# A change to a kernel

A Trainium2 kernel in raw Bass. Each change is traced through the code before it is run; then its result is given, and at the end why.

## The inputs

From the reference program:

~~~python
kernel_name = 'mk_gnn_resnorm_d4_gnn_r64_6934a2'
~~~

The reference program's inputs, by name, type and shape:

~~~text
x: float32 [100000, 64]
src: int32 [50000]
dst: int32 [50000]
edge_weight: float32 [50000]
edge_weight1: float32 [50000, 1]
L0_gnn_W0: float32 [6, 64, 128]
L0_gnn_b0: float32 [128]
L0_gnn_W1: float32 [6, 128, 64]
L0_gnn_b1: float32 [64]
L1_gnn_W_sl: float32 [64, 64]
L1_gnn_b_sl: float32 [64]
L1_gnn_W_sr: float32 [64, 64]
L1_gnn_Wg_l: float32 [64, 256]
L1_gnn_bg_l: float32 [256]
L1_gnn_Wg_r: float32 [64, 256]
L1_gnn_bg_r: float32 [256]
L1_gnn_att: float32 [4, 64]
L1_gnn_b_gat: float32 [64]
L1_gnn_gamma: float32 [64]
L1_gnn_beta: float32 [64]
L2_gnn_W: float32 [64, 64]
L2_gnn_root: float32 [64, 64]
L2_gnn_bias: float32 [64]
L3_gnn_W: float32 [64, 256]
L3_gnn_att_src: float32 [4, 64]
L3_gnn_att_dst: float32 [4, 64]
L3_gnn_bias: float32 [256]
L3_gnn_dense_w: float32 [256, 64]
L3_gnn_dense_b: float32 [64]
~~~

## The kernel

This version passes the check below. Parts that the changes do not touch are left out, as marked.

~~~python
import concourse.bass as bass
from concourse import mybir
from concourse.alu_op_type import AluOpType as ALU
from contextlib import ExitStack
F32 = mybir.dt.float32
I32 = mybir.dt.int32
ACT = mybir.ActivationFunctionType
AX = mybir.AxisListType
N = 100000
E = 50000
D = 64
HID = 128
HOPS = 5
HEADS = 4
P = 128
T = 391
C = T + 1
K8 = 8
NG = C // K8
# ... lines 20 to 24 left out
XL = D + HEADS
RING = 6
# ... lines 27 to 36 left out
        self.handle, self.base = handle, base
    def __call__(self, n):
        return self.handle, self.base + n
class Paced:
    def __init__(self, steps):
        self.steps = steps
        self.number = next(steps, None)
    def to(self, n):
        while self.number is not None and self.number < n:
            self.number = next(self.steps, None)
    def end(self):
        self.to(1 << 30)
class Staggered:
    def __init__(self, chains, apart):
        self.chains, self.apart = [Paced(c) for c in chains], apart
    def to(self, n):
        while True:
            at = [(c.number + i * self.apart, i) for i, c in enumerate(self.chains) if c.number is not None]
            if not at or min(at)[0] >= n:
                return
            c = self.chains[min(at)[1]]
            c.to(c.number + 1)
# ... lines 59 to 68 left out
def bass_gnn_resnorm(nc, x, src, dst, edge_weight, edge_weight1, W0, b0, W1, b1, W_sl, b_sl, W_sr, Wg_l, bg_l,
# ... lines 70 to 73 left out
    def sem(name, total):
        if name not in handles:
            handles[name], counted[name] = nc.alloc_semaphore(name), 0
        s = Sem(handles[name], counted[name])
        counted[name] += total
        return s
    def dram(name, shape, dt=F32):
        return nc.dram_tensor(name, shape, dt, kind="Internal").ap()
    def sb(ctx, name, shape, dt=F32):
        named[name] = named.get(name, 0) + 1
        return ctx.enter_context(nc.sbuf_tensor(f"{name}_{named[name]}", shape, dt))
    x66 = dram("x_with_place", (N * XW // 2, 2))
# ... lines 86 to 91 stand in the diff
    hh, x3 = (dram(n, (CB + RP, XL)) for n in ("h_sage", "x3"))
    srows = dram("head_sums", (RP, W4))
    hs_t = dram("source_features", (RP, D))
    PS = [stack.enter_context(nc.psum_tensor(f"bank{b}", [P, 512], F32)) for b in range(8)]
    ident = sb(stack, "ident", [P, P])
# ... lines 97 to 99 left out
    dsti = sb(stack, "dst_index", [P, C], I32)
# ... lines 101 to 118 left out
    wts = {}
    for n in ("bd_sl", "bd_sr", "bd_gmean", "bd_l2w", "bd_l2root", "bd_l3", "center", "mean"):
        wts[n] = sb(stack, n, [P, P])
# ... lines 122 to 125 left out
        wts[n] = sb(stack, n, shape)
# ... lines 127 to 129 left out
    def weights():
        chain, loaded, spread = sem("chain", 67), sem("weights_loaded", 0), sem("weights_spread", 0)
        with ExitStack() as ctx:
# ... lines 133 to 153 left out
            turned = sb(ctx, "turned", [P, P])
# ... lines 155 to 327 left out
    class Work:
        def __init__(self, ctx, tag, steps, rounds, banks, names, outs, held=None, loads=1, wide=()):
            lanes = len(banks)
            self.steps, self.rounds, self.bank, self.held = steps, rounds, banks, held
            self.mine = [sum(l in self.lanes(r) for r in range(rounds)) for l in range(lanes)]
            self.chain = [sem(f"{tag}_chain{l}", steps * n) for l, n in enumerate(self.mine)]
            self.loaded = [sem(f"{tag}_loaded{l}", 16 * loads * n) for l, n in enumerate(self.mine)]
            self.stored = [[sem(f"{tag}_stored{b}{l}", 16 * k * n) for l, n in enumerate(self.mine)]
                           for b, k in enumerate(outs)]
            self.outs = outs
            self.buf = {n: [sb(ctx, f"{tag}_{n}{l}", [P, 512]) for l in range(lanes)] for n in names}
            self.out = [[sb(ctx, f"{tag}_out{b}{l}", [P, K8 * (XL if b in wide else D)]) for l in range(lanes)]
                        for b in range(len(outs))]
        def lanes(self, r):
            n = len(self.bank)
            return range(n) if self.held is None else range(min(n, self.held - n * r))
        def at(self, r, l, n):
            return self.chain[l](r * self.steps + n)
        def n(self, r, n):
            return r * self.steps + n
        def b(self, name, l):
            return self.buf[name][l][:, :]
# ... lines 350 to 371 left out
    def unturn_sync(e, W, r, n, b, to):
        yield W.n(r, n)
        for l in W.lanes(r):
            e.wait_ge(*W.at(r, l, n))
            table, rows_ = to(l, r)
            e.dma_start(table, W.out[b][l][0:rows_, :]).then_inc(W.stored[b][l].handle, 16)
    def unturn_parts_tensor(e, W, r, n, name, w):
        yield W.n(r, n)
        for l in W.lanes(r):
            e.wait_ge(*W.at(r, l, n))
            for q in range(4):
                two = W.buf[name][l][:, q * P:(q + 1) * P]
# ... lines 384 to 386 left out
    def unturn_parts_vector(e, W, r, n, b, keep=None):
        yield W.n(r, n + 1)
        for l in W.lanes(r):
            e.wait_ge(*W.at(r, l, n + 1))
            e.wait_ge(*W.stored[b][l](16 * r * W.outs[b]))
            to = W.out[b][l][:].rearrange("p (k d) -> p k d", d=XL)
# ... lines 393 to 443 left out
            e.tensor_tensor(W.b(o, l), c, W.b("tmp", l), ALU.mult).then_inc(W.chain[l].handle, 1)
# ... lines 445 to 519 left out
            yield from turn_tensor(e, W, r, U5, piece(W, "xT"))
# ... lines 521 to 554 left out
    ring, of_first, weighted, sums = [], [], [], []
# ... lines 556 to 561 left out
    def columns(tab, g, base=0):
        return tab[base:base + RP, :].rearrange("(p c) d -> p c d", c=C)[:, g * K8:(g + 1) * K8, :]
    def in_slots(n, per):
        return [sum(per(g) for g in range(i, NG, n)) for i in range(n)]
    class Stage:
        def __init__(self, table, top, index, weight, kind, k=0):
# ... lines 568 to 579 left out
        def rows_of(self, g):
            lo = 2 if self.placed else 0
            return ring[g % RING][:, 0:tiles(g), lo:lo + D]
        def ended(self, g):
            return self.fixed(1) if g == NG - 1 else self.summed((g + 1) * K8)
    def gather(e, tab, index, into, top):
        return e.indirect_dma_start(out=into, out_offset=None, in_=tab,
                                    in_offset=bass.IndirectOffsetOnAxis(ap=index, axis=0), bounds_check=top,
                                    oob_is_err=False)
# ... lines 589 to 598 left out
    def stage_tensor(e, st, g, before):
        if g == 0 and before is not None:
            e.wait_ge(*before.fixed(1))
        n = tiles(g) * D
        e.wait_ge(*st.fed(g + 1))
        e.matmul(heads_bank[:, 0:n], ident[:], of_first[g % 2][:].rearrange("p k d -> p (k d)")[:, 0:n],
                 start=g == 0, stop=False).then_inc(st.headed.handle, 1)
    def carry_tensor(e, st, s):
        e.wait_ge(*st.summed(T))
        e.matmul(heads_bank[:, 0:D], link[:], s[:, K8 - 2, :], start=False, stop=True).then_inc(st.carried.handle, 1)
    def feed_vector(e, st, g, wd=None):
# ... lines 610 to 612 left out
        rows_ = st.rows_of(g)
# ... lines 614 to 637 left out
    def fix_vector(e, st, s):
        e.wait_ge(*st.carried(1))
        e.tensor_reduce(s[:, K8 - 1, :], heads_bank[:, :].rearrange("p (k d) -> p d k", d=D), AX.X,
                        ALU.add).then_inc(st.fixed.handle, 1)
    MEAN_LANES = 3
    MEAN_STEPS = {"h": 20, "x3": 15}
# ... lines 644 to 657 left out
    def mean_tensor(e, W, st, kind):
        n = ROWS_OUT[kind]
        for j in range(W.rounds):
            yield from turn_tensor(e, W, j, 0, piece(W, "raw1"), True)
            yield W.n(j, 2)
            e.wait_ge(*st.added(MEAN_LANES * j + W.place + 1))
# ... lines 664 to 666 left out
                yield from unturn_parts_tensor(e, W, j, n, "aT", "lpair")
# ... lines 668 to 671 left out
                yield from unturn_parts_tensor(e, W, j, n, "aT", "g3pair")
# ... lines 673 to 690 left out
    def own_tensor(e, W, r, n):
        for a in range(2):
            half, m = slice(a * D, (a + 1) * D), n + 6 * a
# ... lines 694 to 727 left out
    def own_vector(e, W, r, n):
        for a in range(2):
            yield W.n(r, n + 6 * a + 5)
            for l in W.lanes(r):
# ... lines 732 to 742 stand in the diff
    def mean_due(W, slot, part):
        return (slot + part - 1.2) * W.steps / MEAN_LANES
    def means_sync(e, lanes, kind, tab, into):
        steps = mean_steps(lambda W: mean_sync(e, W, kind, into), lanes)
        for g in range(NG):
            mean_load(e, lanes, tab, g)
            steps.to(mean_due(lanes[0], g - 1, 0))
# ... lines 750 to 752 left out
    def means_tensor(e, st, lanes, kind):
        steps = mean_steps(lambda W: mean_tensor(e, W, st, kind), lanes)
        for g in range(NG):
            if g:
                stage_tensor(e, st, g - 1, None)
            steps.to(mean_due(lanes[0], g, 0))
        stage_tensor(e, st, NG - 1, None)
        carry_tensor(e, st, sums[(NG - 1) % 3])
        steps.end()
    def means_vector(e, st, lanes, kind):
        steps = mean_steps(lambda W: mean_vector(e, W, kind), lanes)
        for g in range(NG):
            r, W = g // MEAN_LANES, lanes[g % MEAN_LANES]
# ... lines 766 to 768 left out
            paced_sums(e, st, g, sums[g % 3], sums[(g - 1) % 3], steps, mean_due(W, g, 0), mean_due(W, g, g < NG - 1))
            e.wait_ge(*st.ended(g))
            if r:
                e.wait_ge(*W.at(r - 1, 0, 3))
            e.tensor_tensor(W.buf["raw2"][0][:].rearrange("p (k d) -> p k d", k=K8), sums[g % 3][:],
                            over(rcnt[:, g * K8:(g + 1) * K8], D), ALU.mult).then_inc(st.added.handle, 1)
        steps.end()
    def main():
        with ExitStack() as ctx:
            stage_buffers(ctx)
            wd = sb(ctx, "w_times_dis", [P, C])
# ... lines 780 to 796 stand in the diff
            tails, heads, cf, cb, hr, dn, contn = (small[:, 0:2], small[:, 2:4], small[:, 5:7], small[:, 7:9],
                                                   small[:, 10:11], small[:, 11:12], small[:, 12:13])
# ... lines 799 to 801 left out
            iot = [a.bitcast(I32) for a in scratch[16:18]]
            V = {n: i + 1 for i, n in enumerate(
                "cleared floats masks tests scans links turned ends carry filled sums counts over kept rooted roots "
                "rounded".split())}
            iv = sem("index_vector", len(V))
            it, ia, counted_ = sem("index_tensor", 3), sem("index_scalar", 1), sem("index_counted", 2)
            dst_in, rest_in = sem("dst_loaded", 16 * 3), sem("edges_loaded", 16 * 5)
            dense = [Work(ctx, f"dense{l}", DENSE_STEPS, len(range(l, DB, DENSE_LANES)), [two],
                          ("in", "xT", "yT", "a", "b", "tmp"), (2, 1, 1, 1), wide=(1, 3))
                     for l, two in enumerate(((PS[0], PS[1]), (PS[2], PS[3]), (PS[5], PS[6])))]
            for l, W in enumerate(dense):
                W.place = l
            xc_put = [sem(f"xc_stored{i}", 16 * n) for i, n in enumerate(in_slots(RING, lambda g: 1))]
            xc_got = [sem(f"xc_gathered{i}", 16 * K8 * n) for i, n in enumerate(in_slots(RING, lambda g: 1))]
# ... lines 816 to 820 left out
            hops = [Stage(x66_rows, N - 1, srci, norm, "placed")]
            for k in range(2, HOPS):
# ... lines 823 to 829 stand in the diff
            y_got = [[sem(f"y_loaded{i}", 16 * n) for i, n in enumerate(in_slots(3, lambda g: 1))] for _ in ups]
            xc_in_got = [sem(f"xc_loaded{i}", 16 * n) for i, n in enumerate(in_slots(3, lambda g: 1))]
            x1v, squared, spread_, rooted = sem("x1_vector", 7 * NG), sem("squared", NG), sem("variance", NG), sem("rooted", NG)
            in_order = hops + [top] + ups
            APART = DENSE_STEPS / DENSE_LANES
            EARLY = 20
            SLOTS = (2 + len(hops)) * NG
            LATE = (len(ups) - 1) * NG
            def early(slot):
                return (slot + 1) / SLOTS * (EARLY * DENSE_STEPS + 2 * APART)
# ... lines 840 to 845 left out
            def xc_gpsimd(e):
                e.wait_ge(*dst_in(48))
# ... lines 848 to 856 stand in the diff
                    e.wait_ge(*xs_out[i](16 * len(range(i, DB, 3))))
                for t in range(T):
# ... lines 859 to 885 stand in the diff
            def conv_out(e, g):
                e.wait_ge(*conv["hidden"](2 * g + 2))
                for k in range(K8):
                    y = K8 * g + k
                    if y >= 3:
                        conv_moved_out(e, y - 3)
                    e.matmul(PS[Y_BANKS[y % 3]][:, 0:K6 * D], hid[k % 2][:, (k // 2) * P:(k // 2 + 1) * P],
# ... lines 893 to 912 stand in the diff
            def conv_out_scalar(e, g):
                e.wait_ge(*y_put[g % 2](16 * K6 * (g // 2)))
                for k in range(0, K8, 2):
                    into, of = y_columns(g, k)
                    e.wait_ge(*conv["product"](K8 * g + k + 1))
                    e.copy(into, of).then_inc(conv["out_a"].handle, 1)
            def conv_out_vector(e, g):
                e.wait_ge(*y_put[g % 2](16 * K6 * (g // 2)))
                for k in range(1, K8, 2):
                    into, of = y_columns(g, k)
# ... lines 923 to 934 stand in the diff
                    e.activation(hid[a][:, :], PS[2 + a][:, :], ACT.Identity,
                                 bias=wts["v_b0"][:, 0:1]).then_inc(conv["biased"].handle, 1)
            def conv_leak(e, g):
                for a in range(2):
                    e.wait_ge(*conv["biased"](2 * g + a + 1))
                    e.scalar_tensor_tensor(hid[a][:, :], hid[a][:, :], 0.01, hid[a][:, :], ALU.mult,
                                           ALU.max).then_inc(conv["hidden"].handle, 1)
            def x1_spread(e, g):
                e.wait_ge(*squared(g + 1))
                e.tensor_reduce(mu[g % 2][:], q_buf[g % 2], AX.X, ALU.add).then_inc(spread_.handle, 1)
            def x1_scale(e, g):
                e.wait_ge(*rooted(g + 1))
                e.wait_ge(*ups[-1].stored[g % 3](16 * (g // 3)))
                e.tensor_tensor(o_buf[g % 3], v_buf[g % 2], over(rs[g % 2][:], D), ALU.mult).then_inc(ups[-1].added.handle, 1)
            def x1_rows(e, g):
                v, m, n = v_buf[g % 2], mu[g % 2], 7 * g
                e.wait_ge(*ups[-1].ended(g))
# ... lines 952 to 955 left out
                e.tensor_tensor(v, sums[g % 3][:], y_in[g % 3], ALU.add).then_inc(x1v.handle, 1)
# ... lines 957 to 971 left out
            with nc.Block() as block:
                @block.gpsimd
                def _(e):
                    e.wait_ge(*iv(V["cleared"]))
                    e.iota(iot[0], pattern=[[1, C]], base=0, channel_multiplier=C).then_inc(counted_.handle, 1)
                    e.iota(iot[1], pattern=[[-1, C]], base=T, channel_multiplier=0).then_inc(counted_.handle, 1)
                    xc_gpsimd(e)
                    place_gpsimd(e)
# ... lines 980 to 985 stand in the diff
                                e.wait_ge(*y_put[i](16 * (HOPS + 1) * in_slots(2, lambda g: 1)[i]))
                        elif before is not None:
                            for i in range(3):
                                e.wait_ge(*before.stored[i](16 * in_slots(3, lambda g: 1)[i]))
                        stage_gpsimd(e, st)
                @block.sync
                def _(e):
                    e.wait_ge(*iv(V["cleared"]))
                    whole = lambda a: a[0:FULL * T].rearrange("(p t) -> p t", t=T)
                    rest = lambda a: row(a[FULL * T:E])
                    e.dma_start(dsti[0:FULL, 0:T], whole(dst)).then_inc(dst_in.handle, 16)
                    e.dma_start(dsti[FULL:P, 0:REST], rest(dst)).then_inc(dst_in.handle, 16)
                    e.dma_start(dsti[0:P, T:C], col(dst[0:(P - 1) * T + 1:T])).then_inc(dst_in.handle, 16)
# ... lines 999 to 1018 left out
                    for g in range(NG):
                        for b in (2 * g, 2 * g + 1):
                            if b + 2 < DB:
                                x_in(b + 2)
# ... lines 1023 to 1055 stand in the diff
                        e.wait_ge(*y_put[i](16 * (HOPS + 1) * in_slots(2, lambda g: 1)[i]))
                    steps = late_steps(dense_sync, e)
                    for n, st in enumerate(ups):
                        def y_load(g):
# ... lines 1060 to 1065 left out
                            e.dma_start(y_in[g % 3], columns(ytab[st.k], g)).then_inc(y_got[n][g % 3].handle, 16)
                            if st.k == 0:
                                e.dma_start(xc_in[g % 3], columns(xc, g)).then_inc(xc_in_got[g % 3].handle, 16)
                        y_load(0)
                        y_load(1)
                        for g in range(NG):
                            if g + 2 < NG:
                                y_load(g + 2)
                            if st.k:
                                e.wait_ge(*st.added(g + 1))
                                e.dma_start(columns(utab[st.k], g), o_buf[g % 3]).then_inc(st.stored[g % 3].handle, 16)
                                steps.to(late(n * NG + g - 1))
                            elif g:
                                e.wait_ge(*st.added(g))
                                e.dma_start(columns(x1, g - 1, CB), o_buf[(g - 1) % 3]).then_inc(st.stored[(g - 1) % 3].handle, 16)
                        if st.k == 0:
                            e.wait_ge(*st.added(NG))
                            e.dma_start(columns(x1, NG - 1, CB), o_buf[(NG - 1) % 3]).then_inc(st.stored[(NG - 1) % 3].handle, 16)
# ... lines 1084 to 1087 left out
                    for i in range(3):
                        e.wait_ge(*ups[-1].stored[i](16 * in_slots(3, lambda g: 1)[i]))
                @block.tensor
                def _(e):
                    e.wait_ge(*iv(V["masks"]))
                    e.matmul(PS[5][:, 0:P], ones[:], diag[:], start=True, stop=True).then_inc(it.handle, 1)
                    e.wait_ge(*iv(V["links"]))
                    e.transpose(PS[6][:, 0:P], link[:], ident[:]).then_inc(it.handle, 1)
# ... lines 1096 to 1120 stand in the diff
                    e.wait_ge(*conv["out_v"](4 * NG))
                    steps = late_steps(dense_tensor, e)
                    for n, st in enumerate(ups):
                        for g in range(NG):
                            if g:
                                stage_tensor(e, st, g - 1, ups[n - 1] if n else top)
                            if st.k:
                                steps.to(late(n * NG + g - 0.2))
                        stage_tensor(e, st, NG - 1, None)
                        carry_tensor(e, st, sums[(NG - 1) % 3])
                    steps.end()
                @block.scalar
                def _(e):
                    e.wait_ge(*iv(V["kept"]))
# ... lines 1135 to 1140 stand in the diff
                    conv_out_scalar(e, NG - 1)
                    steps = late_steps(dense_scalar, e)
                    steps.end()
                    for g in range(NG):
                        e.wait_ge(*x1v(7 * g + 7))
                        e.activation(q_buf[g % 2], v_buf[g % 2], ACT.Square).then_inc(squared.handle, 1)
# ... lines 1147 to 1151 left out
                def _(e):
                    e.memset(dsti[:], NO_NODE)
# ... lines 1154 to 1163 left out
                    e.memset(nsame[:], 0.0).then_inc(iv.handle, 1)
# ... lines 1165 to 1170 left out
                    e.tensor_copy(irest, iot[1]).then_inc(iv.handle, 1)
                    e.wait_ge(*iv(V["floats"]))
# ... lines 1173 to 1178 left out
                    e.tensor_scalar(diag[:], ident[:], d[:, 0:1], None, ALU.mult).then_inc(iv.handle, 1)
                    e.wait_ge(*iv(V["masks"]))
# ... lines 1181 to 1183 left out
                    e.tensor_tensor(sc[:, n], first[:, n], irest[:, n], ALU.mult).then_inc(iv.handle, 1)
                    e.wait_ge(*iv(V["tests"]))
# ... lines 1186 to 1191 left out
                    e.tensor_tensor(lf[:, n], l_[:, n], first[:, n], ALU.mult).then_inc(iv.handle, 1)
                    e.wait_ge(*it(1))
                    e.wait_ge(*later(1))
                    e.wait_ge(*iv(V["scans"]))
# ... lines 1196 to 1200 left out
                    e.tensor_copy(heads[:, 1:2], rc[:, 0:1]).then_inc(iv.handle, 1)
                    e.wait_ge(*it(2))
                    e.wait_ge(*iv(V["links"]))
                    e.tensor_copy(linkT[:], PS[6][:, 0:P])
                    e.tensor_tensor(deg[:, n], dw[:, n], rw[:, n], ALU.add)
                    e.tensor_tensor(cnt[:, n], dc[:, n], rc[:, n], ALU.add).then_inc(iv.handle, 1)
                    e.wait_ge(*iv(V["turned"]))
                    e.tensor_tensor(deg[:, n], deg[:, n], w[:, n], ALU.subtract)
                    e.tensor_tensor(cnt[:, n], cnt[:, n], one[:, n], ALU.subtract).then_inc(iv.handle, 1)
                    e.wait_ge(*it(3))
                    e.wait_ge(*iv(V["ends"]))
                    e.tensor_scalar(link_end[:], linkT[:], ends_in[:], None, ALU.mult)
                    e.tensor_copy(small[:, 5:9], PS[7][:, 0:4]).then_inc(iv.handle, 1)
                    e.wait_ge(*iv(V["carry"]))
                    e.scalar_tensor_tensor(deg[:, n], first[:, n], cf[:, 0:1], deg[:, n], ALU.mult, ALU.add)
                    e.scalar_tensor_tensor(cnt[:, n], first[:, n], cf[:, 1:2], cnt[:, n], ALU.mult, ALU.add).then_inc(iv.handle, 1)
                    e.wait_ge(*iv(V["filled"]))
# ... lines 1218 to 1222 left out
                    e.tensor_copy(mlast[:, T:C], ends_in[:]).then_inc(iv.handle, 1)
                    e.wait_ge(*iv(V["sums"]))
# ... lines 1225 to 1228 left out
                    e.tensor_copy(d[:, T:C], d[:, 0:1]).then_inc(iv.handle, 1)
                    e.wait_ge(*iv(V["counts"]))
# ... lines 1231 to 1234 left out
                    e.tensor_scalar(rr, d, float(-ABSENT), None, ALU.add).then_inc(iv.handle, 1)
                    e.wait_ge(*iv(V["over"]))
# ... lines 1237 to 1239 left out
                    e.tensor_tensor(rr, rr, mlast[:], ALU.mult).then_inc(iv.handle, 1)
                    e.wait_ge(*ia(1))
                    e.reciprocal(r_[:, n], r_[:, n])
                    e.wait_ge(*iv(V["kept"]))
                    e.tensor_scalar(headrow[:], hr, float(GONE), None, ALU.add)
                    e.tensor_scalar(scat[:], rr, float(ABSENT), None, ALU.add).then_inc(iv.handle, 1)
                    e.wait_ge(*iv(V["rooted"]))
                    e.tensor_tensor(r_[:, n], r_[:, n], dw[:, n], ALU.mult).then_inc(iv.handle, 1)
                    e.wait_ge(*iv(V["roots"]))
                    e.tensor_tensor(wd[:, n], w[:, n], r_[:, n], ALU.mult)
                    e.tensor_copy(own[:, n, 1], r_[:, n])
                    e.tensor_copy(own[:, n, 0].bitcast(I32), ipt[:, n]).then_inc(iv.handle, 1)
                    steps = early_steps(dense_vector, e)
                    for g in range(2 * NG):
                        steps.to(early(g))
                    for n, st in enumerate(hops):
                        for g in range(NG):
# ... lines 1257 to 1262 stand in the diff
                            e.tensor_copy(dw[:, 0:T], srci[:, 0:T]).then_inc(combined.handle, 1)
                            e.wait_ge(*combined(1))
                            e.tensor_scalar(dc[:, 0:T], d[:, 0:T], float(ABSENT), None, ALU.is_lt)
# ... lines 1266 to 1270 left out
                            e.tensor_tensor(comb[:, 0:T], rw[:, 0:T], dw[:, 0:T], ALU.add).then_inc(combined.handle, 1)
                    steps.end()
# ... lines 1273 to 1285 stand in the diff
                    steps = late_steps(dense_vector, e)
                    for n, st in enumerate(ups):
                        for g in range(NG):
# ... lines 1289 to 1296 left out
                            if st.k:
                                paced_sums(e, st, g, sums[g % 3], sums[(g - 1) % 3], steps, late(slot - 1), late(slot))
                                e.wait_ge(*st.ended(g))
                                e.wait_ge(*y_got[n][g % 3](16 * (g // 3 + 1)))
                                e.wait_ge(*st.stored[g % 3](16 * (g // 3)))
                                e.tensor_tensor(o_buf[g % 3], sums[g % 3][:], y_in[g % 3], ALU.add).then_inc(st.added.handle, 1)
                                continue
                            paced_sums(e, st, g, sums[g % 3], sums[(g - 1) % 3], none, 0, 0)
# ... lines 1305 to 1311 left out
    def mean_stage(kind, tab, into, parts, own_part=None):
        with ExitStack() as ctx:
# ... lines 1314 to 1320 stand in the diff
                def keep(r, _, l=l):
                    at = (MEAN_LANES * r + l) * K8
                    return parts[:, at:at + K8, :]
                def keep_own(r, _, l=l):
                    at = (MEAN_LANES * r + l) * K8
                    return own_part[:, at:at + K8, :]
                W.keep, W.keep_own = keep, keep_own
            with nc.Block() as block:
# ... lines 1329 to 1332 left out
                def _(e):
                    means_sync(e, lanes, kind, tab, into)
                @block.tensor
                def _(e):
                    means_tensor(e, st, lanes, kind)
# ... lines 1338 to 1376 left out
    def logits2(parts, own_part, lg):
# ... lines 1378 to 1381 left out
        put = [sem(f"features_stored{i}", 16 * n) for i, n in enumerate(in_slots(RING, lambda g: 1))]
        node_in = [sem(f"node_loaded{i}", 16 * n) for i, n in enumerate(in_slots(2, lambda g: 1))]
# ... lines 1384 to 1396 left out
            lanes = [{n: sb(ctx, f"quad_{n}{l}", [P, 512]) for n in ("turned", "z0", "z1", "lin")} for l in range(2)]
# ... lines 1398 to 1541 left out
    def logits3(parts, lg):
# ... lines 1543 to 1546 left out
        with ExitStack() as ctx:
            rows_ = [sb(ctx, f"source_row{i}", [P, K8, XL]) for i in range(RING)]
# ... lines 1549 to 1588 left out
    def softmax_terms(lg, tiny):
        V = {n: i + 1 for i, n in enumerate(
# ... lines 1591 to 1690 left out
    def attend(tab, v2, lg):
        LANES = 3
        HD = 14
        LAST = HD + (17 if v2 else 6)
        STEPS = LAST + 2
        APART = STEPS / LANES
        stack_w = wts["gl_stack" if v2 else "g3_stack"]
        banks = ((PS[0], PS[1]), (PS[2], PS[3]), (PS[5], PS[6]))
        got = [sem(f"features_loaded{i}", 16 * n) for i, n in enumerate(in_slots(LANES, lambda g: 1))]
        mine_in = [sem(f"own_loaded{i}", 16 * n) for i, n in enumerate(in_slots(LANES, lambda g: 1))] if v2 else None
        rated, summed, owned, ended = sem("rated", NG), sem("attend_summed", T - 1), sem("owned", NG), sem("heads_ended", NG)
        kept = [sem(f"sums_stored{i}", 16 * n) for i, n in enumerate(in_slots(LANES, lambda g: 1))]
        cleared, found_head, carried, fixed = (sem("attend_cleared", 1), sem("first_head", 16), sem("attend_carried", 1),
# ... lines 1704 to 1710 stand in the diff
            mine = [sb(ctx, f"own_rows{i}", [P, K8, D])[:] for i in range(LANES)] if v2 else raw
            S = [sb(ctx, f"head_sums{i}", [P, K8, W4]) for i in range(LANES)]
            O = [sb(ctx, f"heads{i}", [P, K8, W4]) for i in range(5)]
# ... lines 1714 to 1724 left out
            def rows_tensor(e, l):
                W = lanes[l]
                for j in range(W.rounds):
                    g = LANES * j + l
                    yield from turn_tensor(e, W, j, 0, piece(W, "raw1"), True)
                    yield W.n(j, 2)
                    e.wait_ge(*ended(g + 1))
                    for i in range(4):
                        q, c = i // 2, i % 2
                        def part(l_, n):
                            lo = n * 2 * W4 + q * W4 + c * P
# ... lines 1736 to 1747 left out
                    yield from turn_tensor(e, W, j, LAST, piece(W, "aT"))
            def rows_scalar(e, l):
                W = lanes[l]
                for j in range(W.rounds):
# ... lines 1752 to 1761 left out
                    if v2:
                        e.wait_ge(*W.stored[0][0](16 * j))
                    else:
                        e.wait_ge(*put[l](16 * K8 * j))
                    e.copy(W.out[0][0][:, :], W.bank[0][0][:, :]).then_inc(W.chain[0].handle, 1)
# ... lines 1767 to 1936 left out
~~~

## The check

Each version is built for the chip and then run in the instruction-level simulator with its race detector on. The run must end, and the outputs must be finite and agree with the reference within bounds. A version can fail by a data race, a semaphore race, a deadlock, NaN or inf, wrong values, a read of memory that it has not written, or a refusal by the build. The simulator fills memory that was never written with NaN and refuses most reads of bytes that still belong to an earlier tile. The race detector takes semaphore waits and drains, with what follows from them, as order. Queue order serves between TensorE's matmuls and transposes, except in the row-tile case below; on another engine it does not order a compute instruction's write after an earlier compute instruction's read, whatever the distance. It also counts as data races, when nothing orders them, two engines on one PSUM bank and 32-partition quadrant, reads included; two matmuls from different row tiles of one tiling mode into one bank and quadrant; and two Pool instructions in which different Q7 cores both read or both write the same 16 partitions, the cores being counted from each operand's start partition. A wait on an engine's compute instruction covers its earlier compute instructions. Most reads of SBUF or PSUM bytes last written under another tensor's name are refused, padding included.

## Change 1, to the kernel above

~~~diff
--- before.py
+++ after.py
@@ -86,6 +86,7 @@
     x66_rows = x66.rearrange("(n a) b -> n (a b)", a=XW // 2)
     xc = dram("xc", (RP, D))
     hop = [xc] + [dram(f"hop{k}", (RP, D)) for k in range(1, HOPS)]
+    ttab = [dram(f"turned{k}", (NG * P, 512)) for k in range(HOPS)]
     ytab = [dram(f"y{k}", (RP, D)) for k in range(HOPS + 1)]
     utab = [None] + [dram(f"u{k}", (RP, D)) for k in range(1, HOPS)] + [ytab[HOPS]]
     x1, x2 = (dram(n, (CB + RP, D)) for n in ("x1", "x2"))
@@ -732,11 +733,11 @@
                 e.wait_ge(*W.at(r, l, n + 6 * a + 5))
                 e.tensor_copy(W.keep_own(r, l)[:, a::2, :], W.bank[l][1][:, 0:4 * HEADS].rearrange("p (q h) -> p q h", h=HEADS)
                               ).then_inc(W.chain[l].handle, 1)
-    def paced_sums(e, st, g, s, s_before, steps, lo, hi):
+    def paced_sums(e, st, g, s, s_before, steps, lo, hi, fix=True):
         for k in range(tiles(g)):
             sum_vector(e, st, g, k, s, s_before)
             steps.to(lo + (hi - lo) * (k + 1) // K8)
-        if g == NG - 1:
+        if g == NG - 1 and fix:
             fix_vector(e, st, s)
     def mean_steps(of, lanes):
         return Staggered([of(W) for W in lanes], lanes[0].steps / MEAN_LANES)
@@ -780,17 +781,17 @@
             w = sb(ctx, "w", [P, C])
             own = sb(ctx, "own_place", [P, C, 2])
             xs = [sb(ctx, f"x_placed{i}", [P, K8, XW]) for i in range(3)]
-            cat = [sb(ctx, f"cat{i}", [P, HOPS + 1, K8, D]) for i in range(2)]
-            turned_t = [sb(ctx, f"conv_in{i}", [P, 512]) for i in range(3)]
+            cat = [sb(ctx, f"cat{i}", [P, HOPS, 512]) for i in range(2)]
+            turned_t = [sb(ctx, f"rows_turned{i}", [P, 512]) for i in range(3)]
             hid = [sb(ctx, f"hidden{i}", [P, 512]) for i in range(2)]
             ybuf = [sb(ctx, f"conv_out{i}", [P, HOPS + 1, K8, D]) for i in range(2)]
             y_in = [ybuf[0][:, i, :, :] for i in range(3)]
             xc_in = [ybuf[0][:, 3 + i, :, :] for i in range(3)]
             o_buf = [ybuf[1][:, i, :, :] for i in range(3)]
             v_buf = [ybuf[1][:, 3 + i, :, :] for i in range(2)]
-            q_buf = [cat[0][:, i, :, :] for i in range(2)]
-            scratch = [c[:].rearrange("p m k d -> p (m k d)")[:, i * C:(i + 1) * C] for c in (cat[0], cat[1], ybuf[0], ybuf[1])
-                       for i in range(7)]
+            q_buf = [cat[0][:, i, :].rearrange("p (k d) -> p k d", d=D) for i in range(2)]
+            scratch = [c[:].rearrange("p m n -> p (m n)")[:, i * C:(i + 1) * C] for c in cat for i in range(6)]
+            scratch += [c[:].rearrange("p m k d -> p (m k d)")[:, i * C:(i + 1) * C] for c in ybuf for i in range(7)]
             d, dnext, one, l_, dw, dc, rw, rc, rr, deg, cnt, _, r_, ipt, irest, sc = scratch[0:16]
             lf = flast
             small = sb(ctx, "small", [P, 24])
@@ -823,7 +824,9 @@
                 hops.append(Stage(hop[k - 1], RP - 1, found, norm, "hop"))
             top = Stage(hop[HOPS - 1], RP - 1, found, norm, "top")
             conv = {n: sem("conv_" + n, per * NG) for n, per in
-                    (("turned", 6), ("moved", 6), ("mult", 6), ("biased", 2), ("hidden", 2), ("product", 8), ("out_a", 4), ("out_v", 4))}
+                    (("turned", 1), ("moved", 1), ("mult", 6), ("biased", 2), ("hidden", 2), ("product", 8), ("out_a", 4), ("out_v", 4))}
+            rows_turned, rows_moved = sem("rows_turned", HOPS * NG), sem("rows_moved", HOPS * NG)
+            rows_kept = [sem(f"rows_kept{i}", 16 * len(range(i, HOPS * NG, 3))) for i in range(3)]
             cat_in = [sem(f"cat_loaded{i}", 16 * HOPS * n) for i, n in enumerate(in_slots(2, lambda g: 1))]
             y_put = [sem(f"y_stored{i}", 16 * (HOPS + 1) * n) for i, n in enumerate(in_slots(2, lambda g: 1))]
             ups = [Stage(utab[k + 1], RP - 1, found, norm, "up", k) for k in range(HOPS - 1, -1, -1)]
@@ -848,9 +851,11 @@
                 for g in range(NG):
                     i = g % RING
                     e.wait_ge(*xc_put[i](16 * (g // RING)))
+                    if g >= RING:
+                        e.wait_ge(*rows_turned(g - RING + 1))
                     for k in range(K8):
                         t = g * K8 + k
-                        gather(e, x, dsti[:, t:t + 1], ring[i][:, k, 0:D], N - 1).then_inc(xc_got[i].handle, 16)
+                        gather(e, x, dsti[:, t:t + 1], flat(ring[i])[:, k * D:(k + 1) * D], N - 1).then_inc(xc_got[i].handle, 16)
             def place_gpsimd(e):
                 e.wait_ge(*iv(V["rounded"]))
                 for i in range(3):
@@ -859,27 +864,49 @@
                     e.indirect_dma_start(out=x66, out_offset=bass.IndirectOffsetOnAxis(ap=place_at[:, t:t + 1], axis=0),
                                          in_=own[:, t, :], in_offset=None, bounds_check=N * XW // 2 - 1,
                                          oob_is_err=False).then_inc(placed.handle, 16)
+            def flat(a):
+                return a[:].rearrange("p k d -> p (k d)")[:, 0:K8 * D]
+            def rows_turn(e, n, g, rows_):
+                e.wait_ge(*rows_moved(n * NG + g))
+                for q in range(4):
+                    m = e.transpose(PS[7][:, q * P:(q + 1) * P], rows_[:, q * P:(q + 1) * P], ident[:])
+                m.then_inc(rows_turned.handle, 1)
+            def xc_turn(e, g):
+                e.wait_ge(*xc_got[g % RING](16 * K8 * (g // RING + 1)))
+                rows_turn(e, 0, g, flat(ring[g % RING]))
+            def hop_turn(e, st, n, g):
+                e.wait_ge(*st.ended(g))
+                rows_turn(e, n, g, sums[g % 3][:].rearrange("p k d -> p (k d)"))
+            def rows_move(e, n, g):
+                u = n * NG + g
+                e.wait_ge(*rows_turned(u + 1))
+                e.wait_ge(*rows_kept[u % 3](16 * (u // 3)))
+                e.copy(turned_t[u % 3][:, :], PS[7][:, :]).then_inc(rows_moved.handle, 1)
+            def rows_keep(e, n, g):
+                u = n * NG + g
+                e.wait_ge(*rows_moved(u + 1))
+                e.dma_start(ttab[n][g * P:(g + 1) * P, :], turned_t[u % 3][:, :]).then_inc(rows_kept[u % 3].handle, 16)
             K6 = HOPS + 1
             Y_BANKS = (5, 6, 7)
-            def conv_turn(e, g, m):
-                n = K6 * g + m
+            def conv_turn(e, g):
+                e.wait_ge(*top.ended(g))
+                if g >= 2:
+                    e.wait_ge(*conv["moved"](g - 1))
+                two = sums[g % 3][:].rearrange("p k d -> p (k d)")
+                for q in range(4):
+                    t = e.transpose(PS[g % 2][:, q * P:(q + 1) * P], two[:, q * P:(q + 1) * P], ident[:])
+                t.then_inc(conv["turned"].handle, 1)
+            def conv_mult(e, g, m):
                 if m == 0:
                     e.wait_ge(*cat_in[g % 2](16 * HOPS * (g // 2 + 1)))
-                    e.wait_ge(*top.ended(g))
-                if n >= 2:
-                    e.wait_ge(*conv["moved"](n - 1))
-                two = cat[g % 2][:, m, :, :].rearrange("p k d -> p (k d)")
-                for q in range(4):
-                    t = e.transpose(PS[n % 2][:, q * P:(q + 1) * P], two[:, q * P:(q + 1) * P], ident[:])
-                t.then_inc(conv["turned"].handle, 1)
-            def conv_mult(e, g, m):
-                n = K6 * g + m
-                e.wait_ge(*conv["moved"](n + 1))
-                if m == 0 and g:
-                    e.wait_ge(*conv["biased"](2 * g))
+                    if g:
+                        e.wait_ge(*conv["biased"](2 * g))
+                if m == HOPS:
+                    e.wait_ge(*conv["moved"](g + 1))
+                rhs = turned_t[g % 3][:, :] if m == HOPS else cat[g % 2][:, m, :]
                 for a in range(2):
                     half = slice(a * D, (a + 1) * D)
-                    t = e.matmul(PS[2 + a][:, :], wts["w0pair"][half, m, :], turned_t[n % 3][half, :], start=m == 0, stop=m == HOPS)
+                    t = e.matmul(PS[2 + a][:, :], wts["w0pair"][half, m, :], rhs[half, :], start=m == 0, stop=m == HOPS)
                 t.then_inc(conv["mult"].handle, 1)
             def conv_moved_out(e, y):
                 e.wait_ge(*conv["out_v" if y % 2 else "out_a"](y // 2 + 1))
@@ -893,20 +920,18 @@
                              wts["w1cat"][:].rearrange("p k m -> p (k m)"), start=True,
                              stop=True).then_inc(conv["product"].handle, 1)
             def conv_tensor(e, g):
-                conv_turn(e, g, 0)
-                conv_turn(e, g, 1)
+                conv_turn(e, g)
+                for m in range(HOPS + 1):
+                    conv_mult(e, g, m)
                 if g:
                     conv_out(e, g - 1)
-                for m in range(K6):
-                    conv_mult(e, g, m)
-                    if m + 2 < K6:
-                        conv_turn(e, g, m + 2)
-            def conv_move(e, g, m):
-                n = K6 * g + m
-                e.wait_ge(*conv["turned"](n + 1))
-                if n >= 3:
-                    e.wait_ge(*conv["mult"](n - 2))
-                e.copy(turned_t[n % 3][:, :], PS[n % 2][:, :]).then_inc(conv["moved"].handle, 1)
+            def conv_move(e, g):
+                e.wait_ge(*conv["turned"](g + 1))
+                if g < 3:
+                    e.wait_ge(*rows_kept[g](16 * len(range(g, HOPS * NG, 3))))
+                else:
+                    e.wait_ge(*conv["mult"](K6 * (g - 2)))
+                e.copy(turned_t[g % 3][:, :], PS[g % 2][:, :]).then_inc(conv["moved"].handle, 1)
             def y_columns(g, k):
                 y = K8 * g + k
                 return (ybuf[g % 2][:, :, k, :], PS[Y_BANKS[y % 3]][:, 0:K6 * D].rearrange("p (k d) -> p k d", d=D))
@@ -923,12 +948,9 @@
                     e.wait_ge(*conv["product"](K8 * g + k + 1))
                     e.tensor_copy(into, of).then_inc(conv["out_v"].handle, 1)
             def conv_scalar(e, g):
-                conv_move(e, g, 0)
-                conv_move(e, g, 1)
+                conv_move(e, g)
                 if g:
                     conv_out_scalar(e, g - 1)
-                for m in range(2, K6):
-                    conv_move(e, g, m)
                 e.wait_ge(*conv["mult"](K6 * (g + 1)))
                 e.wait_ge(*conv["product"](K8 * g))
                 for a in range(2):
@@ -980,6 +1002,7 @@
                     e.wait_ge(*placed(16 * T))
                     for i in range(RING):
                         e.wait_ge(*xc_put[i](16 * in_slots(RING, lambda g: 1)[i]))
+                    e.wait_ge(*rows_turned(NG))
                     for st, before in zip(in_order, [None] + in_order):
                         if st is ups[0]:
                             for i in range(2):
@@ -1023,33 +1046,41 @@
                             x_out(b)
                         i = g % RING
                         e.wait_ge(*xc_got[i](16 * K8 * (g // RING + 1)))
-                        e.dma_start(columns(xc, g), ring[i][:, :, 0:D]).then_inc(xc_put[i].handle, 16)
+                        e.dma_start(columns(xc, g), flat(ring[i]).rearrange("p (k d) -> p k d", d=D)).then_inc(xc_put[i].handle, 16)
                         steps.to(early(g - 1))
+                        if g:
+                            rows_keep(e, 0, g - 1)
+                    rows_keep(e, 0, NG - 1)
                     for g in range(NG):
                         steps.to(early(NG + g - 1))
                     for n, st in enumerate(hops):
                         for g in range(NG):
                             e.wait_ge(*st.ended(g))
                             e.dma_start(columns(hop[n + 1], g), sums[g % 3][:]).then_inc(st.stored[g % 3].handle, 16)
+                            if g >= 2:
+                                rows_keep(e, n + 1, g - 2)
                             steps.to(early((2 + n) * NG + g - 1))
+                        rows_keep(e, n + 1, NG - 2)
+                        rows_keep(e, n + 1, NG - 1)
                     steps.end()
                     def cat_load(g):
                         if g >= 2:
-                            e.wait_ge(*conv["turned"](6 * (g - 1)))
+                            e.wait_ge(*conv["mult"](K6 * (g - 1)))
                         for m in range(HOPS):
-                            e.dma_start(cat[g % 2][:, m, :, :], columns(hop[m], g)).then_inc(cat_in[g % 2].handle, 16)
+                            e.dma_start(cat[g % 2][:, m, :], ttab[m][g * P:(g + 1) * P, :]).then_inc(cat_in[g % 2].handle, 16)
                     def y_store(g):
                         e.wait_ge(*conv["out_a"](4 * (g + 1)))
                         e.wait_ge(*conv["out_v"](4 * (g + 1)))
                         for k in range(HOPS + 1):
                             e.dma_start(columns(ytab[k], g), ybuf[g % 2][:, k, :, :]).then_inc(y_put[g % 2].handle, 16)
                     for i in range(3):
-                        e.wait_ge(*hops[-1].stored[i](16 * in_slots(3, lambda g: 1)[i]))
+                        e.wait_ge(*rows_kept[i](16 * len(range(i, HOPS * NG, 3))))
                     cat_load(0)
                     for g in range(1, NG):
                         cat_load(g)
-                        if g >= 2:
-                            y_store(g - 2)
+                        if g >= 3:
+                            y_store(g - 3)
+                    y_store(NG - 3)
                     y_store(NG - 2)
                     y_store(NG - 1)
                     for i in range(2):
@@ -1096,25 +1127,34 @@
                     e.wait_ge(*iv(V["ends"]))
                     e.matmul(PS[7][:, 0:2], link[:], tails, start=True, stop=True)
                     e.matmul(PS[7][:, 2:4], linkT[:], heads, start=True, stop=True).then_inc(it.handle, 1)
+                    e.wait_ge(*iv(V["carry"]))
                     steps = early_steps(dense_tensor, e)
                     for g in range(2 * NG):
+                        if 1 <= g <= NG:
+                            xc_turn(e, g - 1)
                         steps.to(early(g))
                     for n, st in enumerate(hops):
                         for g in range(NG):
                             if g:
                                 stage_tensor(e, st, g - 1, hops[n - 1] if n else None)
+                            if g >= 2:
+                                hop_turn(e, st, n + 1, g - 2)
                             steps.to(early((2 + n) * NG + g - 0.2))
                         stage_tensor(e, st, NG - 1, None)
+                        hop_turn(e, st, n + 1, NG - 2)
                         carry_tensor(e, st, sums[(NG - 1) % 3])
+                        hop_turn(e, st, n + 1, NG - 1)
                     steps.end()
                     for W in dense:
                         e.wait_ge(*W.at(EARLY - 1, 0, DENSE_STEPS))
+                    e.wait_ge(*rows_moved(HOPS * NG))
                     for g in range(1, NG):
                         stage_tensor(e, top, g - 1, hops[-1])
-                        if g == NG - 1:
-                            stage_tensor(e, top, g, None)
-                            carry_tensor(e, top, cat[g % 2][:, HOPS, :, :])
-                        conv_tensor(e, g - 1)
+                        if g >= 2:
+                            conv_tensor(e, g - 2)
+                    stage_tensor(e, top, NG - 1, None)
+                    conv_tensor(e, NG - 2)
+                    carry_tensor(e, top, sums[(NG - 1) % 3])
                     conv_tensor(e, NG - 1)
                     conv_out(e, NG - 1)
                     e.wait_ge(*conv["out_a"](4 * NG))
@@ -1135,6 +1175,17 @@
                     e.activation(r_[:, 0:T], r_[:, 0:T], ACT.Sqrt).then_inc(ia.handle, 1)
                     e.preload_act_table_set("natural_log_exp_and_others")
                     steps = early_steps(dense_scalar, e)
+                    for g in range(2 * NG):
+                        if 1 <= g <= NG:
+                            rows_move(e, 0, g - 1)
+                        steps.to(early(g))
+                    for n in range(1, HOPS):
+                        for g in range(NG):
+                            if g >= 2:
+                                rows_move(e, n, g - 2)
+                            steps.to(early((1 + n) * NG + g))
+                        rows_move(e, n, NG - 2)
+                        rows_move(e, n, NG - 1)
                     steps.end()
                     for g in range(NG):
                         conv_scalar(e, g)
@@ -1257,6 +1308,7 @@
                             slot = (2 + n) * NG + g
                             feed_vector(e, st, g, wd)
                             e.wait_ge(*st.stored[g % 3](16 * (g // 3)))
+                            e.wait_ge(*rows_turned((n + 1) * NG + max(0, g - 2)))
                             paced_sums(e, st, g, sums[g % 3], sums[(g - 1) % 3], steps, early(slot - 1), early(slot))
                         if n == 0:
                             e.tensor_copy(d[:, 0:T], found[:, 0:T])
@@ -1273,13 +1325,19 @@
                     none = Paced(iter(()))
                     for g in range(NG):
                         feed_vector(e, top, g)
+                        if g >= 3:
+                            e.wait_ge(*conv["turned"](g - 2))
+                        else:
+                            e.wait_ge(*rows_turned(HOPS * NG))
+                            e.wait_ge(*hops[-1].stored[g](16 * in_slots(3, lambda g: 1)[g]))
+                        paced_sums(e, top, g, sums[g % 3], sums[(g - 1) % 3], none, 0, 0, False)
+                        if g >= 3:
+                            conv_out_vector(e, g - 3)
                         if g >= 2:
-                            e.wait_ge(*conv["turned"](6 * (g - 1)))
-                        paced_sums(e, top, g, cat[g % 2][:, HOPS, :, :], cat[(g - 1) % 2][:, HOPS, :, :], none, 0, 0)
-                        if g >= 2:
-                            conv_out_vector(e, g - 2)
-                        if g:
-                            conv_leak(e, g - 1)
+                            conv_leak(e, g - 2)
+                    conv_out_vector(e, NG - 3)
+                    conv_leak(e, NG - 2)
+                    fix_vector(e, top, sums[(NG - 1) % 3])
                     conv_out_vector(e, NG - 2)
                     conv_leak(e, NG - 1)
                     conv_out_vector(e, NG - 1)
@@ -1314,7 +1372,7 @@
             stage_buffers(ctx)
             st = Stage(tab, CB + RP - 1, comb, None, "mean")
             names = ("raw1", "raw2", "xT", "aT") + (("z0", "z1", "lin") if kind == "h" else ("a", "tmp"))
-            lanes = [Work(ctx, f"rows{l}", MEAN_STEPS[kind], len(range(l, NG, MEAN_LANES)), [two], names, (1,), wide=(0,))
+            lanes = [Work(ctx, f"lane{l}", MEAN_STEPS[kind], len(range(l, NG, MEAN_LANES)), [two], names, (1,), wide=(0,))
                      for l, two in enumerate(((PS[0], PS[1]), (PS[2], PS[3]), (PS[5], PS[6])))]
             for l, W in enumerate(lanes):
                 W.place = l
@@ -1704,7 +1762,7 @@
                                                sem("attend_fixed", 1))
         put = [sem(f"attend_put{l}", 16 * K8 * n) for l, n in enumerate(in_slots(LANES, lambda g: 1))] if not v2 else None
         with ExitStack() as ctx:
-            lanes = [Work(ctx, f"attend{l}", STEPS, n, [banks[l]], ("raw1", "xT", "aT", "a", "b", "tmp", "gt0", "gt1"),
+            lanes = [Work(ctx, f"lane{l}", STEPS, n, [banks[l]], ("raw1", "xT", "aT", "a", "b", "tmp", "gt0", "gt1"),
                           (1 if v2 else 0,)) for l, n in enumerate(in_slots(LANES, lambda g: 1))]
             hs = [sb(ctx, f"features{i}", [P, K8, D]) for i in range(LANES)]
             raw = [W.buf["raw1"][0][:].rearrange("p (k d) -> p k d", k=K8) for W in lanes]
~~~

### Trace

1. The diff in order:
- `ttab`: five DRAM tables of (NG*P, 512).
- `paced_sums` gains `fix`.
- `cat` shrinks from 3072 to 2560 floats per partition, and `scratch` becomes 12 + 14 slices. `q_buf` is reshaped.
- `conv` "turned"/"moved" drop from 6 to 1 per group. New semaphores are `rows_turned`, `rows_moved` and `rows_kept[3]`.
- `xc_gpsimd` gathers into `flat(ring[i])`. The helpers `rows_turn`, `xc_turn`, `hop_turn`, `rows_move` and `rows_keep` use PS[7] and `turned_t`.
- `conv_turn` reads `sums`, and `conv_mult` reads `cat` directly for m < 5.
- The gpsimd, sync, tensor, scalar and vector loops are rescheduled.
- Tags "rows{l}" and "attend{l}" both become "lane{l}".

2. Counts: NG = 49 and HOPS = 5; `hops` holds 4 stages. Turns number 49 + 4*49 = 245 = `HOPS * NG`. Moves run over n = 0 and n = 1..4, also 245. `rows_keep` covers the same u, so each `rows_kept[i]` total is exact.

3. Scratch: slices 0..5 lie in cat0, 6..11 in cat1 and 12..18 in ybuf0; 6*392 = 2352 fits 2560. Printed uses reach index 17, and lines 799-801 are left out. `cat_load(0)` overwrites d, dw, dc and rw only after all `rows_kept`, which follows from vector sums of the last hop, later than the `combined` block. SBUF use falls.

4. Ring in flat form. Does a skipped gather leave bytes unwritten? Missing edges are partition 127, t >= 343, so g = 42 and later. Slot 42%6 = 0 had all 512 columns written in partition 127 at g = 36; slots 1..5 likewise by g = 41. In the placed stage, tile k = 7 may extend past column 512, but its first six groups use valid sources, so they write it before any skip. Reuse: gather g waits `xc_put` and `rows_turned(g - RING + 1)`; at g = 6 that is 1, the turn of group 0. The stages wait `rows_turned(NG)`. Both readers are covered.

5. PS[7]. The index matmuls write it, and vector reads it into `small[:, 5:9]`, whose increment is V["carry"]; tensor now waits `iv(V["carry"])`. Each turn u waits `rows_moved(u)`, so scalar has emptied turn u-1. Conv uses 7 in `Y_BANKS`, after `rows_moved(HOPS * NG)`. Dense banks are 0-3, 5 and 6. The heads bank's definition is left out, but its accumulation is open while conv uses 0-3 and 5-7.

6. `turned_t` in the early phase: move u waits `rows_kept[u % 3](16 * (u // 3))`; u = 3 needs 16, the store of u = 0. The store waits `rows_moved(u + 1)`. Only one store per slot is in flight, so the count is unambiguous.

7. `sums` against `hop_turn`. Vector at (n, g) waits `rows_turned((n + 1) * NG + max(0, g - 2))`. At g = 3 that is (n+1)*49+1, group 0's turn, the last reader of slot 0. At g = 48 it is +46, group 45's turn. At g = 0 all turns of the earlier table are done. The last group's turn waits `ended(48)`, the fix, and is issued after `carry_tensor`.

8. Is there a cycle in the hop loops? Tensor trip g issues `stage_tensor(g-1)`, `hop_turn(g-2)`, then dense steps to slot g-0.2. Vector slot g needs the turn of g-3, issued in tensor trip g-1, whose own wait on vector is for slot g-3; `stage_tensor(g-2)` before it needs the feed of slot g-2. Vector's dense steps in slot g-2 are fed by tensor trip g-1, before the turn that waits on that slot. Scalar trip g has run steps to slot g-1 before `rows_move(g-2)`. Its store wait concerns group g-5, kept in sync trip g-3. Sync already waits `ended(g)`, so its added wait for move g-2 asks for less. At the end, turn 47 precedes carry, then fix, then turn 48; scalar has already run to slot 48.

9. Same question for the xc phase. Sync trip g runs dense steps to early(g-1) before `rows_keep(0, g-1)`. That needs tensor, scalar and vector's dense steps only through early(g-1), plus vector's index work, which takes nothing from later gathers. The dense sync generator is partly left out; its loads already tolerate sync trailing vector by more than one slot in the hops. No cycle appears.

10. Conv buffers. `conv_turn(g)` writes PS[g%2] after `moved(g-1)`, group g-2's copy. `conv_move(g)` writes `turned_t[g%3]`: for g < 3 after all stores of that slot, else after `mult(6*(g-2))`, the last product of group g-3. `cat_load(g)` waits `mult(6*(g-1))`, group g-2. Accumulators restart after `biased(2*g)`. The two halves go to banks 2 and 3, so the row tiles do not share a bank.

11. Layout: `rows_turn` makes four 128x128 transposes of [P, 512], as the former conv turn did from reloaded rows. The table block is stored and loaded unchanged as [P, 512], so `rhs[half, :]` has its former meaning, and matmul operands start at partitions 0 and 64 together.

12. Top-stage `sums`: for g >= 3 vector waits `conv["turned"](g - 2)`, the turn of group g-3; for g < 3 it waits all hop turns and stores. At g = 48 it waits 46, so `fix_vector` writing slot 0 follows turn 45. The first up stage waits all `y_put`, hence all conv turns.

13. Conv order. Tensor trip g does stage g-1 and conv g-2, ending in `conv_out(g-3)`, which needs leak g-3 from vector trip g-1. Its bank reuse needs `conv_out_vector(g-3)` in vector trip g, whose earlier waits are turn g-3 and feed, both already served. Scalar issues `conv_out_scalar(g-3)` after `conv_move(g-2)`, turned first. In sync, `y_store(g-2)` comes in trip g+1 after `cat_load(g+1)`; that load needs only mults of g-1, and the store needs outputs of g-2, produced before `conv_out(g)` reuses the buffer.
Tail: conv 47, carry, conv 48; vector does out 46, leak 47, fix, out 47, leak 48, out 48. Leak 47 needs bias 47, which needs products through group 46, so fix is reached before conv 48.

14. Shared "lane" tags. Handles now run mean h, attend, mean x3, attend in base order. Could a reserved total go unspent? Chain waits are `r * steps + n`, so rounds after the first hold only if a round spends exactly `steps`. Attend passes the same True to `turn_tensor` on "raw1" as the means do, which suggests `loaded` is spent in both; the loading lines are left out. Rounds 17, 16, 16 agree. Attend without v2 reserves no `stored`. The merge saves nine handles against five added.

15. `q_buf` is written after `x1v`, beyond all ups, hence after the last `cat` matmul. Tables are read only after `rows_kept` totals, so DRAM write and read are ordered.

16. No fault was found. The riskiest new access is the reuse of `sums` under tensor transposes, closed by `e.wait_ge(*rows_turned((n + 1) * NG + max(0, g - 2)))`. Remaining doubt is an unseen scratch index above 25, or unseen dense pacing and lane loads. The forecast is a pass.

Verdict before the run: it passes the check (chance of passing: 82 in 100).

### Result

The version passed the check. It also gave the right result on a Trainium2 chip.

## Why change 1 passed

A near version deadlocked:

~~~text
DeadlockException: Deadlock detected!
simulate(): machine quiescent with 13 timeline(s) still parked — deadlock:
  Core 0: PE waits for SP, SP waits for ACT, ACT waits for PE.
  Core 0: PE is stuck at I-19312 (EventSemaphore, just before kernel.py:358): dense0_loaded0 (Sem111) is 0 and must be >= 16. SP I-15052 (DMACopy, kernel.py:479) would add 16, but comes 1 instruction after I-15051, where SP is stuck; 32 more instructions would add to it.
  Core 0: SP is stuck at I-15051 (DMACopy, kernel.py:888): rows_moved (Sem175) is 0 and must be >= 1. ACT I-30230 (TensorCopy, kernel.py:884) would add 1, but comes 4 instructions after I-30224, where ACT is stuck; 244 more instructions woul
~~~

From that version to this one:

~~~diff
--- before.py
+++ after.py
@@ -734,9 +734,9 @@
                 e.tensor_copy(W.keep_own(r, l)[:, a::2, :], W.bank[l][1][:, 0:4 * HEADS].rearrange("p (q h) -> p q h", h=HEADS)
                               ).then_inc(W.chain[l].handle, 1)
-    def paced_sums(e, st, g, s, s_before, steps, lo, hi):
+    def paced_sums(e, st, g, s, s_before, steps, lo, hi, fix=True):
         for k in range(tiles(g)):
             sum_vector(e, st, g, k, s, s_before)
             steps.to(lo + (hi - lo) * (k + 1) // K8)
-        if g == NG - 1:
+        if g == NG - 1 and fix:
             fix_vector(e, st, s)
     def mean_steps(of, lanes):
@@ -1048,7 +1048,7 @@
                         e.wait_ge(*xc_got[i](16 * K8 * (g // RING + 1)))
                         e.dma_start(columns(xc, g), flat(ring[i]).rearrange("p (k d) -> p k d", d=D)).then_inc(xc_put[i].handle, 16)
+                        steps.to(early(g - 1))
                         if g:
                             rows_keep(e, 0, g - 1)
-                        steps.to(early(g - 1))
                     rows_keep(e, 0, NG - 1)
                     for g in range(NG):
@@ -1331,5 +1331,5 @@
                             e.wait_ge(*rows_turned(HOPS * NG))
                             e.wait_ge(*hops[-1].stored[g](16 * in_slots(3, lambda g: 1)[g]))
-                        paced_sums(e, top, g, sums[g % 3], sums[(g - 1) % 3], none, 0, 0)
+                        paced_sums(e, top, g, sums[g % 3], sums[(g - 1) % 3], none, 0, 0, False)
                         if g >= 3:
                             conv_out_vector(e, g - 3)
@@ -1338,4 +1338,5 @@
                     conv_out_vector(e, NG - 3)
                     conv_leak(e, NG - 2)
+                    fix_vector(e, top, sums[(NG - 1) % 3])
                     conv_out_vector(e, NG - 2)
                     conv_leak(e, NG - 1)
~~~

The easiest place to break is the start of the xc phase, where sync must feed the dense lanes before it waits on their consumers. Now `steps.to(early(g - 1))` stands before `rows_keep(0, g - 1)`.

At g = 0, `early(-1)` is 0, so sync issues no dense step. Tensor and scalar run to `early(0)` before group 0's turn and move. In the near version sync reached `rows_keep(0, 0)` at g = 1 before `steps.to(early(0))`, which issues the first load. The message shows this: PE waits for `dense0_loaded0` >= 16, which SP I-15052 would add; SP is stuck one instruction earlier, at I-15051, on `rows_moved` >= 1; ACT waits for PE, four instructions before that move. The rule comes from the code and the message: a queue in order cannot issue a load behind a wait that needs it.

The near version held a second cycle, not run. Its `paced_sums` reached `fix_vector` at g = 48 before `conv_leak(e, 46)`. The fix waits for `carry_tensor`, issued after `conv_tensor(e, NG - 2)`, whose `conv_out` of group 46 waits for that leak. Passing `False` and placing `fix_vector` after `conv_leak(e, NG - 2)` removes it.

The trace in hindsight. The forecast was right. Step 9 decided it, by noting that sync runs the dense steps to `early(g-1)` before the keep; step 13 closed the second cycle by tracing the tail through the fix.

One false detail is in step 3: "overwrites d, dw, dc and rw". `rw` is scratch index 6, the first slice of `cat[1]`, so `cat_load(1)` overwrites it. That load also follows the `rows_kept` waits, so the conclusion stands.

Another is in step 15: "beyond all ups". `x1_rows` raises `x1v` group by group inside the last up stage, after `ups[-1].ended(g)`, so `q_buf` is written while that stage still runs. The first up stage starts only after all `y_put`, which follow the last `cat` matmul, so that conclusion stands too.

Steps 3, 5, 9 and 14 rested partly on left-out lines: scratch uses, the heads bank, dense pacing and the lane loads, where step 14 used "suggests". The pass settles these for the check, and the chip gave the right result.

To carry over. When a paced producer's queue gains a wait on work that other engines do between paced steps, check at the first trip that it issues the loads for those steps before that wait. When a carry moves later on one engine, check that the wait on it has not stayed ahead of work that the carry's predecessors need.
